# A change to a kernel

A Trainium2 kernel in Tile for eight cores. Each change is traced through the code before it is run; then its result is given, and at the end why.

## The inputs

The reference program's inputs, by name, type and shape, before any split over the cores:

~~~text
x: bfloat16 [128, 128, 256]
adj: bfloat16 [128, 128, 128]
L0_gnn_w_se: bfloat16 [3, 256]
L0_gnn_b_se: bfloat16 [3]
L0_gnn_conv1_w: bfloat16 [256, 256, 1]
L0_gnn_bn1_g: bfloat16 [256]
L0_gnn_bn1_b: bfloat16 [256]
L0_gnn_bn1_m: bfloat16 [256]
L0_gnn_bn1_v: bfloat16 [256]
L0_gnn_conv2_w: bfloat16 [256, 256, 17]
L0_gnn_bn2_g: bfloat16 [256]
L0_gnn_bn2_b: bfloat16 [256]
L0_gnn_bn2_m: bfloat16 [256]
L0_gnn_bn2_v: bfloat16 [256]
L0_gnn_w_msg: bfloat16 [256, 256]
L0_gnn_b_msg: bfloat16 [256]
L0_gnn_w_ih: bfloat16 [768, 512]
L0_gnn_b_ih: bfloat16 [768]
L0_gnn_w_hh: bfloat16 [768, 256]
L0_gnn_b_hh: bfloat16 [768]
L1_gnn_W1: bfloat16 [5, 256, 512]
L1_gnn_b1: bfloat16 [5, 512]
L1_gnn_W2: bfloat16 [5, 512, 256]
L1_gnn_b2: bfloat16 [5, 256]
L1_gnn_fusion_w: bfloat16 [5]
~~~

## The kernel

This version passes the check below. Parts that the changes do not touch are left out, as marked.

~~~python
import numpy as np
import ml_dtypes
import concourse.bass as bass
import concourse.tile as tile
from concourse import mybir
from concourse.replica_groups import get_cc_xor_peer_info
BF = mybir.dt.bfloat16
F32 = mybir.dt.float32
ALU = mybir.AluOpType
ACT = mybir.ActivationFunctionType
AX = mybir.AxisListType
RG = [list(range(8))]
EPS = 1e-5
GROUPS = [list(range(25)), list(range(9)), [0, 9, 10, 11, 12, 13, 14],
          [6, 7, 8, 12, 13, 14], [3, 4, 5, 9, 10, 11]]
GN = [25, 9, 7, 6, 6]
GOFF = [0, 100, 136, 164, 188, 212]
NC_ = 212
def input_shard_spec():
    ax = ("core_a", "core_b", "hbm")
    return {"x": (ax, None, None), "adj": (ax, None, None)}
def _tables():
# ... lines 23 to 36 left out
    t["eye32"] = np.tile(np.eye(32), (4, 1))
# ... lines 38 to 42 left out
    gid = np.array([g for g in range(1, 5) for _ in range(4 * GN[g])])
    g1[:112] = (gid[:, None] == gid[None, :])
    for g in range(1, 5):
        g1[111 + g] = gid == g
# ... lines 47 to 62 left out
def kernel(tc, ins, outs):
    nc = tc.nc
    x, adj, out = ins["x"], ins["adj"], outs[0]
    MM, TR = nc.tensor.matmul, nc.tensor.transpose
    tab_np, toff = _tables()
# ... lines 68 to 70 left out
    with st:
        P = st.enter_context(tc.sbuf_pool(name="persist", bufs=1))
        C_cm = tc.sbuf_pool(name="conv", bufs=1)
        pp = tp = st.enter_context(tc.psum_pool(name="pp", bufs=8))
        tab = P.tile([128, tab_np.shape[1]], BF, name="tab")
        nc.sync.dma_start(out=tab[:, 0:128], in_=tab_d[:, 0:128])
        def T(k):
            o, w = toff[k]
            return tab[:, o:o + w]
        ident = T("ident")
        C = st.enter_context(C_cm)
        C2 = st.enter_context(tc.sbuf_pool(name="conv2", bufs=1))
        CW = st.enter_context(tc.sbuf_pool(name="cwork", bufs=2))
        nat_cm = tc.sbuf_pool(name="nat", bufs=1)
        N = nat_cm.__enter__()
        xt = P.tile([128, 4, 4, 256], BF, name="xt")
        xr = x.rearrange("(j g) (c n) d -> j n (g c) d", g=4, n=32)
        for gh in range(2):
            for j in range(4):
                eng = nc.sync if j % 2 == 0 else nc.scalar
                eng.dma_start(out=xt[32 * j:32 * j + 32, 2 * gh:2 * gh + 2].rearrange("p g c d -> p (g c) d"),
                              in_=xr[j, :, 8 * gh:8 * gh + 8])
        c1_n = C2.tile([128, 2, 256], BF, name="c1_n", offset=25600)
        nc.scalar.dma_start(out=c1_n[:], in_=ins["L0_gnn_conv1_w"].rearrange("(a p) i k -> p a (i k)", p=128))
        c2_n = C2.tile([128, 2, 256, 17], BF, name="c2_n", offset=0)
        nc.scalar.dma_start(out=c2_n[:, 0], in_=ins["L0_gnn_conv2_w"][0:128])
        vecA = P.tile([14, 128], BF, name="vecA")
        vecB = P.tile([40, 128], BF, name="vecB")
        vro = {}
        r = 0
        for nm, w_, pat in (("L0_gnn_bn1_g", 2, "(a p) -> a p"), ("L0_gnn_bn1_b", 2, "(a p) -> a p"),
                            ("L0_gnn_bn1_m", 2, "(a p) -> a p"), ("L0_gnn_bn1_v", 2, "(a p) -> a p"),
                            ("L0_gnn_w_se", 6, "s (k p) -> (s k) p"),
# ... lines 104 to 107 left out
            vro[nm] = r
            src = ins[nm].rearrange(pat, p=128)
            if r < 14:
                nc.gpsimd.dma_start(out=vecA[r:r + w_, :], in_=src)
            else:
                nc.sync.dma_start(out=vecB[r - 14:r - 14 + w_, :], in_=src)
            r += w_
        adjP = P.tile([128, 4, 32], BF, name="adjP")
        ar = adj.rearrange("(j g) n m -> j n g m", g=4)
        for j in range(4):
            nc.sync.dma_start(out=adjP[32 * j:32 * j + 32], in_=ar[j, 0:32, :, 0:32])
        nc.sync.dma_start(out=tab[:, 128:], in_=tab_d[:, 128:])
        nc.sync.dma_start(out=c2_n[:, 1], in_=ins["L0_gnn_conv2_w"][128:256])
        wmsg_n = C2.tile([128, 2, 256], BF, name="wmsg_n", offset=26624)
        nc.sync.dma_start(out=wmsg_n[:], in_=ins["L0_gnn_w_msg"].rearrange("(a p) i -> p a i", p=128))
        msgb = N.tile([128, 256], BF, name="msgb")
        nc.sync.dma_start(out=msgb[:], in_=ins["L0_gnn_b_msg"].rearrange("(o d) -> o d", o=1).broadcast_to([128, 256]))
        bse = P.tile([128, 3], BF, name="bse")
        nc.sync.dma_start(out=bse[:], in_=ins["L0_gnn_b_se"].rearrange("(o d) -> o d", o=1).broadcast_to([128, 3]))
        adj_n = N.tile([128, 8, 2, 128], BF, name="adj_n")
        nc.sync.dma_start(out=adj_n[:], in_=adj.rearrange("b n m -> (b n m)").rearrange("(q p r m) -> p q r m", p=128, r=2, m=128))
        whh_n = N.tile([128, 6, 256], BF, name="whh_n")
        nc.sync.dma_start(out=whh_n[:], in_=ins["L0_gnn_w_hh"].rearrange("(a p) i -> p a i", p=128))
        wih_n = N.tile([128, 6, 512], BF, name="wih_n")
        nc.sync.dma_start(out=wih_n[:], in_=ins["L0_gnn_w_ih"].rearrange("(a p) i -> p a i", p=128))
        w1 = P.tile([128, 5, 2, 512], BF, name="w1")
        w2 = P.tile([128, 5, 4, 256], BF, name="w2")
        fw = P.tile([128, 5], BF, name="fw")
        nc.sync.dma_start(out=fw[:], in_=ins["L1_gnn_fusion_w"].rearrange("(o d) -> o d", o=1).broadcast_to([128, 5]))
        P1 = P.tile([128, 4, NC_], BF, name="P1")
        P2a = P.tile([128, 4, 100], BF, name="P2a")
        P2b = P.tile([128, 4, 112], BF, name="P2b")
        SA = P.tile([128, 4, 256], BF, name="SA")
        SB = P.tile([128, 4, 256], BF, name="SB")
        o_ones, o_g1 = toff["ones"][0], toff["g1"][0]
        b2d = ins["L1_gnn_b2"]
        nc.sync.dma_start(out=P2a[100:101], in_=tab_d[0:1, o_ones:o_ones + 100].unsqueeze(1).broadcast_to([1, 4, 100]))
        nc.sync.dma_start(out=P2b[112:116], in_=tab_d[112:116, o_g1:o_g1 + 112].unsqueeze(1).broadcast_to([4, 4, 112]))
        nc.sync.dma_start(out=SA[100:101], in_=b2d[0:1, :].unsqueeze(1).broadcast_to([1, 4, 256]))
        nc.sync.dma_start(out=SB[112:116], in_=b2d[1:5, :].unsqueeze(1).broadcast_to([4, 4, 256]))
        mhalf = P.tile([128, 20], F32, name="mhalf")
        nc.gpsimd.memset(mhalf[:], -0.5)
        def rsqrt_eps(dst, var, n, shape_tmp):
            t = P.tile([128, n], F32, name=shape_tmp)
            nc.vector.tensor_scalar(out=t[:], in0=var, scalar1=EPS, scalar2=None, op0=ALU.add)
            return nc.gpsimd.tensor_tensor(out=dst, in0=t[:], in1=mhalf[:, 0:n], op=ALU.pow)
        c1p = C.tile([128, 2, 16, 4, 36], BF, name="c1p")
        nc.vector.memset(c1p[:, :, :, :, 0:2], 0.0)
        nc.vector.memset(c1p[:, :, :, :, 34:36], 0.0)
        AL = N.tile([128, 16, 32], BF, name="AL")
        AR = N.tile([128, 16, 32], BF, name="AR")
# ... lines 159 to 162 left out
        flip = [0]
        def evac(dst, src):
            flip[0] ^= 1
            if flip[0]:
                nc.vector.tensor_copy(dst, src)
            else:
                nc.scalar.copy(dst, src)
        def wtrans_unit(nat, na, w, k0, kk, ev=evac):
            ps = pp.tile([128, kk, na * 128], BF, name="wps", tag="pp")
            for k in range(kk):
                for a in range(na):
                    TR(ps[:, k, 128 * a:128 * a + 128], nat[:, a, 128 * (k0 + k):128 * (k0 + k) + 128], ident)
            ev(w[:, k0:k0 + kk, :], ps[:])
        hT = P.tile([128, 2, 16, 128], BF, name="hT")
        st6 = P.tile([128, 16, 6], F32, name="st6")
        mv = P.tile([128, 16, 2], F32, name="mv")
        rstd = P.tile([128, 16], F32, name="rstd")
        nmr = P.tile([128, 16], F32, name="nmr")
        xn = C2.tile([128, 4, 4, 256], BF, name="xn", offset=17408)
        hTv = hT[:].rearrange("p k (h j e) (c n) -> p k h e j c n", h=2, e=2, n=32)
        c1T = P.tile([128, 2, 256], BF, name="c1T")
        wmT = P.tile([128, 2, 256], BF, name="wmT")
        vT = P.tile([128, 54], F32, name="vT")
        bni = P.tile([128, 4], F32, name="bni")
        bsc = P.tile([128, 4], F32, name="bsc")
        bbi = P.tile([128, 4], F32, name="bbi")
        brz = P.tile([128, 4], F32, name="brz")
        wse = P.tile([128, 3, 2], BF, name="wse")
# ... lines 191 to 194 left out
        c2T = C.tile([128, 2, 17, 256], BF, name="c2T")
        ET = mybir.EngineType
        rts = [P.tile([128, 4], F32, name=f"rt{g}") for g in range(4)]
        def ln_stats(g):
            gs = slice(4 * g, 4 * g + 4)
            for c in range(4):
                nc.vector.bn_stats(out=st6[:, 4 * g + c, :], in_=xt[:, g, c, :])
            for c in range(4):
                nc.vector.bn_aggr(out=mv[:, 4 * g + c, :], in_=st6[:, 4 * g + c, :])
            nc.vector.tensor_scalar(out=rts[g][:], in0=mv[:, gs, 1], scalar1=EPS, scalar2=None, op0=ALU.add)
            nc.gpsimd.tensor_tensor(out=rstd[:, gs], in0=rts[g][:], in1=mhalf[:, 0:4], op=ALU.pow)
            if g < 3:
                nc.vector.tensor_scalar(out=nmr[:, gs], in0=mv[:, gs, 0], scalar1=-1.0, scalar2=None, op0=ALU.mult)
                nc.gpsimd.tensor_tensor(out=nmr[:, gs], in0=nmr[:, gs], in1=rstd[:, gs], op=ALU.mult)
        def ln_apply(g):
            for c in range(4):
                i = 4 * g + c
                if g < 3:
                    nc.scalar.activation(out=xn[:, g, c, :], in_=xt[:, g, c, :], func=ACT.Relu, bias=nmr[:, i:i + 1],
                                         scale=rstd[:, i:i + 1])
                else:
                    nc.vector.tensor_scalar(out=xn[:, g, c, :], in0=xt[:, g, c, :], scalar1=mv[:, i, 0:1],
                                            scalar2=rstd[:, i:i + 1], op0=ALU.subtract, op1=ALU.mult)
        def ln_trans(g):
            ps = pp.tile([128, 2, 4, 128], BF, name="tps", tag="pp")
            for c in range(4):
                for k in range(2):
                    TR(ps[:, k, c, :], xn[:, g, c, 128 * k:128 * k + 128], ident)
            return ps
        def ln_evac(g, ps):
            for k in range(2):
                nc.vector.tensor_scalar(out=hTv[:, k, g // 2, g % 2], in0=ps[:, k].rearrange("p c (j n) -> p j c n", n=32),
                                        scalar1=0.0, scalar2=None, op0=ALU.max)
        def bn_pow(i):
            v = vro[("L0_gnn_bn1_v", "L0_gnn_bn2_v")[i]]
            rsqrt_eps(bni[:, 2 * i:2 * i + 2], vT[:, v:v + 2], 2, f"bnt{i}")
        def bn_consts(i):
            q = ("L0_gnn_bn1_", "L0_gnn_bn2_")[i]
            sl = slice(2 * i, 2 * i + 2)
            vv = lambda nm: vT[:, vro[q + nm]:vro[q + nm] + 2]
            nc.vector.tensor_mul(bsc[:, sl], bni[:, sl], vv("g"))
            nc.vector.tensor_mul(bbi[:, sl], bsc[:, sl], vv("m"))
            nc.vector.tensor_sub(bbi[:, sl], vv("b"), bbi[:, sl])
        def conv1_unit(m, h, jp):
            b0 = 8 * h + 4 * jp
            ps = pp.tile([128, 4, 128], F32, name="c1ps", tag="pp")
            for k in range(2):
                MM(ps[:], c1T[:, k, 128 * m:128 * m + 128], hT[:, k, b0:b0 + 4, :], start=k == 0, stop=k == 1)
            return nc.scalar.activation(out=c1p[:, m, b0:b0 + 4, :, 2:34].rearrange("p b f s -> p b s f"),
                                        in_=ps[:].rearrange("p b (s f) -> p b s f", f=4), func=ACT.Relu,
                                        bias=bbi[:, m:m + 1], scale=bsc[:, m:m + 1])
        c2u = [(k, t0) for k in range(2) for t0 in range(0, 17, 4)]
        def c2_unit(eng):
            k, t0 = c2u.pop(0)
            tn = min(4, 17 - t0)
            ps = pp.tile([128, tn, 256], BF, name="c2ps", tag="pp")
            for t in range(tn):
                for a in range(2):
                    TR(ps[:, t, 128 * a:128 * a + 128], c2_n[:, a, 128 * k:128 * k + 128, t0 + t], ident)
            if eng is nc.scalar:
                nc.scalar.copy(c2T[:, k, t0:t0 + tn, :], ps[:])
            else:
                nc.vector.tensor_copy(c2T[:, k, t0:t0 + tn, :], ps[:])
        with tc.manual_schedule(engines={ET.PE, ET.Pool, ET.DVE, ET.Activation}):
            ln_stats(0)
            wtrans_unit(c1_n, 2, c1T, 0, 2, nc.scalar.copy)
            ps = pp.tile([128, 64], BF, name="vps", tag="pp")
            TR(ps[:, 0:14], vecA[:], ident[0:14, 0:14])
            ln_stats(1)
            nc.vector.tensor_copy(vT[:, 0:14], ps[:, 0:14])
# ... lines 265 to 275 left out
            nc.vector.tensor_copy(wse[:], vT[:, vro["w_se"]:vro["w_se"] + 6].rearrange("p (s k) -> p s k", k=2))
            conv1_unit(0, 0, 0)
            pg2 = ln_trans(2)
            conv1_unit(0, 0, 1)
            ln_apply(3)
            ln_evac(2, pg2)
            pg3 = ln_trans(3)
            conv1_unit(1, 0, 0)
            conv1_unit(1, 0, 1)
            ln_evac(3, pg3)
            ps = pp.tile([128, 64], BF, name="vps", tag="pp")
            TR(ps[:, 0:40], vecB[:], ident[0:40, 0:40])
            nc.vector.tensor_copy(vT[:, 14:54], ps[:, 0:40])
            bn_pow(1)
        front = tc.manual_schedule(engines={ET.PE, ET.Pool, ET.DVE, ET.Activation})
        front.__enter__()
        msg = N.tile([128, 16, 256], BF, name="msg")
        def msg_unit(q):
            ps = pp.tile([128, 2, 256], F32, name="mps", tag="pp")
            for i in range(2):
                b = 2 * q + i
                for k in range(2):
                    MM(ps[:, i, :], hT[:, k, b, :], wmT[:, k, :], start=k == 0, stop=k == 1)
            mt = msg[:, 2 * q:2 * q + 2, :]
            nc.vector.tensor_tensor(out=mt, in0=ps[:], in1=msgb[:].unsqueeze(1).broadcast_to([128, 2, 256]), op=ALU.add)
            nc.scalar.activation(out=mt, in_=mt, func=ACT.Relu)
        def s_unit():
            sps = pp.tile([128, 16, 3], F32, name="sps", tag="pp")
            for b in range(16):
                for k in range(2):
                    MM(sps[:, b, :], hT[:, k, b, :], wse[:, :, k], start=k == 0, stop=k == 1)
            yield
            sf = N.tile([128, 16, 3], F32, name="sf")
            nc.vector.tensor_tensor(out=sf[:], in0=sps[:], in1=bse[:].unsqueeze(1).broadcast_to([128, 16, 3]), op=ALU.add)
            yield
            nc.vector.tensor_copy(AR[:, :, 0:3], sf[:])
            yield
            nc.vector.tensor_scalar_mul(AL[:, :, 0:3], AR[:, :, 0:3], 2.0)
            s2 = N.tile([128, 16, 3], F32, name="s2")
            nc.vector.tensor_mul(s2[:], AR[:, :, 0:3], AR[:, :, 0:3])
            yield
            sq = N.tile([128, 16], F32, name="sq")
            nc.vector.reduce_sum(out=sq[:], in_=s2[:], axis=AX.X)
            yield
            sqh = AR[:, :, 5]
            nc.vector.tensor_copy(sqh, sq[:])
            yield
            sql = N.tile([128, 16], F32, name="sql")
            nc.vector.tensor_sub(sql[:], sq[:], sqh)
            yield
            nc.vector.tensor_copy(AR[:, :, 6], sql[:])
            yield
            nc.vector.tensor_scalar_mul(AL[:, :, 3:5], AR[:, :, 5:7], -1.0)
            yield
        ALT = N.tile([128, 4, 128], BF, name="ALT")
        ART = N.tile([128, 4, 128], BF, name="ART")
        E = N.tile([128, 4, 4, 128], BF, name="E")
        At = N.tile([128, 16, 128], BF, name="At")
        nmpT = P.tile([128, 2, 16, 128], BF, name="nmpT")
        def al_unit():
            ps = pp.tile([128, 2, 4, 128], BF, name="aps", tag="pp")
            for q, src in enumerate((AL, AR)):
                for g in range(4):
                    TR(ps[:, q, g, :], src[:, 4 * g:4 * g + 4, :], ident)
            nc.vector.tensor_copy(ALT[:], ps[:, 0])
            nc.scalar.copy(ART[:], ps[:, 1])
        def dist_unit(j):
            ps = pp.tile([128, 4, 128], F32, name="eps", tag="pp")
            sl = slice(32 * j, 32 * j + 32)
            for g in range(4):
                MM(ps[:, g, :], ALT[sl, g, :], ART[sl, g, :], start=True, stop=True, tile_position=(32 * j, 0))
            nc.scalar.activation(out=E[:, :, j, :], in_=ps[:], func=ACT.Exp)
        last_at = [None]
        def adj_unit(h):
            ps = pp.tile([128, 4, 2, 128], BF, name="adps", tag="pp")
            for q in range(4):
                for r in range(2):
                    TR(ps[:, q, r, :], adj_n[:, 2 * q + h, r, :], ident)
            for r in range(2):
                last_at[0] = nc.vector.tensor_mul(
                    At[:, 8 * h:8 * h + 8, :].rearrange("p b (n r) -> p r b n", r=2)[:, r],
                    E[:, 2 * h:2 * h + 2].rearrange("p g j (n r) -> p r (g j) n", r=2)[:, r],
                    ps[:, :, r, :].rearrange("p q (b n) -> p q b n", b=2))
        def nmp_unit(q, k):
            ps = pp.tile([128, 4, 128], F32, name="nps", tag="pp")
            for i in range(4):
                b = 4 * q + i
                MM(ps[:, i, :], msg[:, b, 128 * k:128 * k + 128], At[:, b, :], start=True, stop=True)
            evac(nmpT[:, k, 4 * q:4 * q + 4, :], ps[:])
        wihT = P.tile([128, 4, 768], BF, name="wihT")
        whhT = P.tile([128, 2, 768], BF, name="whhT")
        sel = T("sel")
        adjE = N.tile([128, 4, 32], BF, name="adjE")
        t5 = N.tile([128, 5, 4, 32], BF, name="t5")
        deg = N.tile([128, 20], F32, name="deg")
        dz = N.tile([128, 20], F32, name="dz")
        dinv = N.tile([128, 20], F32, name="dinv")
        Bn = N.tile([128, 20, 32], BF, name="Bn")
        BD = N.tile([128, 20, 4, 32], BF, name="BD")
        nw1 = P.tile([128, 1], F32, name="nw1")
        fe = P.tile([128, 5], F32, name="fe")
        nw0 = fe[:, 0:1]
        def deg_unit():
            nc.vector.tensor_tensor(out=adjE[:], in0=adjP[:], in1=T("eye32").unsqueeze(1).broadcast_to([128, 4, 32]), op=ALU.add)
            nc.vector.tensor_tensor(out=t5[:], in0=adjE[:].unsqueeze(1).broadcast_to([128, 5, 4, 32]),
                                    in1=T("pmask").rearrange("p (a m) -> p a m", m=32).unsqueeze(2).broadcast_to([128, 5, 4, 32]),
                                    op=ALU.mult)
            nc.vector.reduce_sum(out=deg[:], in_=t5[:].rearrange("p a g m -> p (a g) m"), axis=AX.X)
            nc.vector.tensor_scalar(out=dz[:], in0=deg[:], scalar1=0.0, scalar2=None, op0=ALU.is_equal)
            nc.vector.tensor_add(deg[:], deg[:], dz[:])
            nc.gpsimd.tensor_tensor(out=dinv[:], in0=deg[:], in1=mhalf[:], op=ALU.pow)
        def bd_unit():
            with tc.issue_after(last_at[0].ins):
                nc.vector.tensor_scalar(out=dz[:], in0=dz[:], scalar1=-1.0, scalar2=1.0, op0=ALU.mult, op1=ALU.add)
                nc.vector.tensor_mul(dinv[:], dinv[:], dz[:])
                nc.vector.tensor_tensor(out=Bn[:], in0=t5[:].rearrange("p a g m -> p (a g) m"),
                                        in1=dinv[:].unsqueeze(2).broadcast_to([128, 20, 32]), op=ALU.mult)
                for j in range(4):
                    nc.vector.tensor_scalar(out=BD[:, :, j, :], in0=Bn[:], scalar1=T("bmask")[:, j:j + 1], scalar2=None, op0=ALU.mult)
                fmx = N.tile([128, 1], F32, name="fmx")
                nc.vector.reduce_max(out=fmx[:], in_=fw[:], axis=AX.X)
                nfm = N.tile([128, 1], F32, name="nfm")
                nc.vector.tensor_scalar_mul(nfm[:], fmx[:], -1.0)
                nc.scalar.activation(out=fe[:], in_=fw[:], func=ACT.Exp, bias=nfm[:, 0:1])
                fs = N.tile([128, 1], F32, name="fs")
                nc.vector.reduce_sum(out=fs[:], in_=fe[:], axis=AX.X)
                fr = N.tile([128, 1], F32, name="fr")
                nc.vector.reciprocal(fr[:], fs[:])
                nc.vector.tensor_scalar(out=fe[:], in0=fe[:], scalar1=fr[:, 0:1], scalar2=None, op0=ALU.mult)
                fi = N.tile([128, 5], F32, name="fi")
                nc.vector.tensor_mul(fi[:], fe[:], T("ind"))
                nc.vector.reduce_sum(out=nw1[:], in_=fi[:], axis=AX.X)
        def p1_unit(hf):
            dv3 = dinv[:].rearrange("p (a g) -> p a g", g=4)
            ps = pp.tile([128, 2, 256], F32, name="p1ps", tag="pp")
            for i in range(2):
                for a in range(5):
                    MM(ps[:, i, GOFF[a]:GOFF[a + 1]], BD[:, 4 * a + 2 * hf + i, :, :], sel[:, GOFF[a]:GOFF[a + 1]],
                       start=True, stop=True)
            for a in range(5):
                w_ = GOFF[a + 1] - GOFF[a]
                nc.vector.tensor_tensor(out=P1[:, 2 * hf:2 * hf + 2, GOFF[a]:GOFF[a + 1]], in0=ps[:, :, GOFF[a]:GOFF[a + 1]],
                                        in1=dv3[:, a, 2 * hf:2 * hf + 2].unsqueeze(2).broadcast_to([128, 2, w_]), op=ALU.mult)
        def p2_unit():
            ps = pp.tile([128, 4, 128], F32, name="p2ps", tag="pp")
            for g in range(4):
                MM(ps[0:100, g, 0:100], sel[:, 0:100], P1[:, g, 0:100], start=True, stop=True)
            nc.scalar.copy(P2a[0:100], ps[0:100, :, 0:100])
            ps = pp.tile([128, 4, 128], F32, name="p3ps", tag="pp")
            for g in range(4):
                MM(ps[0:112, g, 0:112], sel[:, 100:212], P1[:, g, 100:212], start=True, stop=True)
            nc.vector.tensor_tensor(out=P2b[0:112], in0=ps[0:112, :, 0:112],
                                    in1=T("g1")[0:112].unsqueeze(1).broadcast_to([112, 4, 112]), op=ALU.mult)
        xcT = P.tile([128, 2, 16, 128], BF, name="xcT")
        V, G = nc.vector, nc.gpsimd
        lo, hi = slice(0, 35), slice(1, 36)
        foff = {nm: 20480 + 2304 * i for i, nm in enumerate(
            ("E11", "E31", "E10", "E30", "F12", "F32", "F11", "F31", "F13", "F33"))}
        FT = {}
        def X(f, h):
            return c1p[:, :, 8 * h:8 * h + 8, f, :]
        def ftile(nm):
            if nm not in FT:
                FT[nm] = C2.tile([128, 2, 16, 36], BF, name=nm, offset=foff[nm])
            return FT[nm]
        def fsub(nm, h, a, b, w, eng):
            eng.tensor_tensor(out=ftile(nm)[:, :, 8 * h:8 * h + 8, 0:w], in0=a, in1=b, op=ALU.subtract)
        def fh(nm, h):
            return ftile(nm)[:, :, 8 * h:8 * h + 8, :]
        def f_e11(h): fsub("E11", h, X(2, h), X(3, h), 36, G)
        def f_e31(h): fsub("E31", h, X(0, h)[..., hi], X(3, h)[..., lo], 35, G)
        def f_e10(h): fsub("E10", h, X(0, h), X(1, h), 36, G)
        def f_e30(h): fsub("E30", h, X(2, h), X(1, h), 36, G)
        def f_12(h): fsub("F12", h, X(1, h)[..., lo], X(3, h)[..., lo], 35, V)
        def f_32(h): fsub("F32", h, X(1, h)[..., hi], X(3, h)[..., lo], 35, V)
        def f_11(h): fsub("F11", h, fh("E10", h)[..., lo], fh("E11", h)[..., lo], 35, V)
        def f_31(h): fsub("F31", h, fh("E10", h)[..., hi], fh("E11", h)[..., lo], 35, V)
        def f_13(h): fsub("F13", h, fh("E30", h)[..., lo], fh("E31", h)[..., lo], 35, V)
        def f_33(h): fsub("F33", h, fh("E30", h)[..., hi], fh("E31", h)[..., lo], 35, V)
        fname = {(1, 2): "F12", (3, 2): "F32", (2, 1): "E11", (1, 1): "F11", (3, 1): "F31", (2, 3): "E31",
                 (1, 3): "F13", (3, 3): "F33"}
        wt = c2T[:, :, 0:16, :].rearrange("p k (a t) o -> p t k a o", t=4)
        Wt = {(1, 1): wt[:, 0], (1, 3): wt[:, 1], (3, 1): wt[:, 2], (3, 3): wt[:, 3]}
        woff = {"w21": 0, "w23": 4096, "w22": 8192, "w12": 12288, "w32": 16384}
        def wadd(j, a, b, eng, ks=(0, 1)):
            nm = f"w{j[0]}{j[1]}"
            if j not in Wt:
                Wt[j] = C2.tile([128, 2, 4, 256], BF, name=nm, offset=woff[nm])[:]
            for k in ks:
                eng.tensor_tensor(out=Wt[j][:, k], in0=a[:, k], in1=b[:, k], op=ALU.add)
        def prod(h, j1, j0):
            ps = pp.tile([128, 2, 8, 32], F32, name="cps", tag="pp")
            hs = slice(8 * h, 8 * h + 8)
            for m in range(2):
                f = X(3, h) if (j1, j0) == (2, 2) else fh(fname[j1, j0], h)
                ops = [(Wt[j1, j0][:, k, a, 128 * m:128 * m + 128], f[:, k, :, a:a + 32])
                       for k in range(2) for a in range(4)]
                if j1 != 2 and j0 != 2:
                    q = (j1 - 1) + (j0 - 1) // 2
                    ops += [(c2T[:, k, 16, 128 * m:128 * m + 128], c1p[:, k, hs, q, 4:36]) for k in range(2)]
                for i, (l, r_) in enumerate(ops):
                    MM(ps[:, m], l, r_, start=i == 0, stop=i == len(ops) - 1)
            return ps
        def wtile(nm):
            return CW.tile([128, 2, 8, 32], F32, name=nm, bufs=1 if nm[0] == "w" else 2)
        hph = hT[:].rearrange("p k b (s f) -> p f k b s", f=4)
        xph = xcT[:].rearrange("p k b (s f) -> p f k b s", f=4)
        def conv2(h):
            hs = slice(8 * h, 8 * h + 8)
            def scaled_add(out, ps, t):
                for m in range(2):
                    V.scalar_tensor_tensor(out=out[:, m], in0=ps[:, m], scalar=bsc[:, 2 + m:3 + m], in1=t[:, m],
                                           op0=ALU.mult, op1=ALU.add)
            ps = prod(h, 2, 2)
            a22 = wtile("a22")
            for m in range(2):
                nc.scalar.activation(out=a22[:, m], in_=ps[:, m], func=ACT.Copy, scale=bsc[:, 2 + m:3 + m])
            yield
            ws = {}
            for j0 in (1, 3):
                q0 = (j0 - 1) // 2
                ps = prod(h, 2, j0)
                vq = wtile("vq")
                scaled_add(vq, ps, a22)
                for q1 in range(2):
                    ws[q1, q0] = wtile(f"w{q1}{q0}")
                    G.tensor_tensor(out=ws[q1, q0][:], in0=vq[:], in1=hph[:, 2 * q1 + q0, :, hs], op=ALU.add)
                yield
            for j1 in (1, 3):
                q1 = (j1 - 1) // 2
                ps = prod(h, j1, 2)
                for q0 in range(2):
                    scaled_add(ws[q1, q0], ps, ws[q1, q0])
                yield
                for j0 in (1, 3):
                    q0 = (j0 - 1) // 2
                    ps = prod(h, j1, j0)
                    y = ws[q1, q0]
                    scaled_add(y, ps, y)
                    for m in range(2):
                        nc.scalar.activation(out=xph[:, 2 * q1 + q0, m, hs], in_=y[:, m], func=ACT.Relu, bias=bbi[:, 2 + m:3 + m])
                    yield
        def run(gen, n=99):
            for _ in range(n):
                if next(gen, gen) is gen:
                    return
        def wsums(ks):
            wadd((2, 1), wt[:, 0], wt[:, 2], V, ks)
            wadd((2, 3), wt[:, 1], wt[:, 3], V, ks)
            wadd((2, 2), Wt[2, 1], Wt[2, 3], V, ks)
        sg = s_unit()
        run(sg, 1)
        f_e11(0)
        f_e31(0)
        c2_unit(nc.vector)
        run(sg, 2)
        conv1_unit(0, 1, 0)
        c2_unit(nc.vector)
        run(sg, 2)
        deg_unit()
        conv1_unit(0, 1, 1)
        c2_unit(nc.vector)
        run(sg, 1)
        bn_consts(1)
        run(sg, 1)
        conv1_unit(1, 1, 0)
        c2_unit(nc.scalar)
        run(sg, 1)
        conv1_unit(1, 1, 1)
        c2_unit(nc.vector)
        run(sg)
        wtrans_unit(wmsg_n, 2, wmT, 0, 2, nc.scalar.copy)
        c2_unit(nc.vector)
        c2_unit(nc.scalar)
        wsums((0,))
        c2_unit(nc.vector)
        c2_unit(nc.scalar)
        c2_unit(nc.vector)
        al_unit()
        nc.scalar.dma_start(out=w1[:], in_=ins["L1_gnn_W1"].rearrange("g (k p) e -> p g k e", p=128))
        nc.scalar.dma_start(out=w2[:], in_=ins["L1_gnn_W2"].rearrange("g (k p) e -> p g k e", p=128))
        wsums((1,))
        for j in range(4):
            dist_unit(j)
        wadd((1, 2), wt[:, 0], wt[:, 1], G)
        cA = conv2(0)
        run(cA, 1)
        front.__exit__(None, None, None)
        st.enter_context(tc.manual_schedule(engines={ET.PE, ET.Pool}))
        f_e10(0)
        f_12(0)
        nc.vector.tensor_add(brz[:], vT[:, vro["L0_gnn_b_ih"]:vro["L0_gnn_b_ih"] + 4],
                             vT[:, vro["L0_gnn_b_hh"]:vro["L0_gnn_b_hh"] + 4])
        adj_unit(0)
        msg_unit(0)
        run(cA, 1)
        msg_unit(1)
        msg_unit(2)
        msg_unit(3)
        run(cA, 1)
        f_e30(0)
        f_32(0)
        f_11(0)
        adj_unit(1)
        wadd((3, 2), wt[:, 2], wt[:, 3], G)
        for k in range(2):
            wtrans_unit(whh_n, 6, whhT, k, 1)
        run(cA, 1)
        bd_unit()
        f_13(0)
        for k in range(2):
            wtrans_unit(wih_n, 6, wihT, k, 1)
        run(cA, 1)
        f_31(0)
        for k in range(2, 4):
            wtrans_unit(wih_n, 6, wihT, k, 1)
        for k in range(2):
            nmp_unit(0, k)
        run(cA, 1)
        f_33(0)
        f_e11(1)
        f_e31(1)
        for k in range(2):
            nmp_unit(1, k)
        msg_unit(4)
        run(cA, 1)
        p1_unit(0)
        msg_unit(5)
        f_e10(1)
        f_e30(1)
        run(cA, 1)
        msg_unit(6)
        msg_unit(7)
        p1_unit(1)
        f_12(1)
        f_32(1)
        run(cA)
        for q in range(2, 4):
            for k in range(2):
                nmp_unit(q, k)
        p2_unit()
        for f in (f_11, f_13, f_31, f_33):
            f(1)
        nat_cm.__exit__(None, None, None)
        W = tc.sbuf_pool(name="work", bufs=2, reuse_waits="tile")
        W = st.enter_context(W)
        L = st.enter_context(tc.sbuf_pool(name="late", bufs=1, reuse_waits="tile"))
        D = st.enter_context(tc.tile_pool(name="obuf", bufs=1, space=bass.MemoryType.DRAM))
        pieces = [(0, 1, 1), (0, 0, 1), (0, 2, 1), (0, 3, 1), (1, 1, 1), (1, 0, 1), (1, 2, 1), (1, 3, 1)]
        obs = [D.tile([32, 2 * n, 32, 256], BF, name=f"ob{i}") for i, (h, c, n) in enumerate(pieces)]
# ... lines 626 to 628 left out
        def gather_out(i, fin):
            h, c, n = pieces[i]
            ob = obs[i]
            for arm in tc.SwitchCoreId([ET.Pool, ET.SP], n=128):
                r = arm.logical % 8
                if r:
                    peer = get_cc_xor_peer_info(arm.logical, r, node_id_4=arm.node_id_4)
                    cc.remote_dma(ob[4 * r:4 * r + 4].rearrange("j e n d -> j n e d"), fin,
                                  remote_sem=cc.sems[i], pid=peer.peer_pid, routing_id=peer.peer_routing_id,
                                  dma_engine_mask=peer.peer_dma_mask)
                else:
                    cc.wait_entry_barrier(synchronizes=[ob[:]])
                    for e in range(2):
                        for q in range(n):
                            c_ = c + q
                            nc.sync.dma_start(out=own[:, 2 * h + e, 32 * c_:32 * c_ + 32], in_=fin[:, e * n + q, :])
                    cnt = sum(get_cc_xor_peer_info(arm.logical + q, q, node_id_4=arm.node_id_4).peer_dma_mask.bit_count()
                              for q in range(1, 8))
                    cc.wait_inc(cc.sems[i], cnt, acquire=[ob[:]])
                    nc.sync.dma_start(out=ov[4:, 2 * h:2 * h + 2, 32 * c:32 * (c + n)].rearrange("q g n d -> q g (n d)"),
                                      in_=ob[4:].rearrange("q (g e) n d -> q g (e n d)", g=2))
        oTs = {}
        def gates(h, c, n, m):
            hs = slice(8 * h, 8 * h + 8)
            ns = slice(32 * c, 32 * (c + n))
            if m == 0:
                oTs[h, c] = W.tile([128, 2, 2, n, 4, 32], BF, name=f"oT{n}")
            oT = oTs[h, c]
            rhs = [xcT[:, 0, hs, ns], xcT[:, 1, hs, ns], nmpT[:, 0, hs, ns], nmpT[:, 1, hs, ns]]
            hh = [hT[:, 0, hs, ns], hT[:, 1, hs, ns]]
            def gate(off, ih, wh):
                ps = pp.tile([128, 8, 32 * n], F32, name="gps", tag="pp")
                o = off + 128 * m
                ops = []
                if wh:
                    ops += [(whhT[:, k, o:o + 128], hh[k]) for k in range(2)]
                if ih:
                    ops += [(wihT[:, k, o:o + 128], rhs[k]) for k in (2, 3, 0, 1)]
                for q, (l, r_) in enumerate(ops):
                    MM(ps[:], l, r_, start=q == 0, stop=q == len(ops) - 1)
                return ps
            w_ = lambda nm, dt: W.tile([128, 8, 32 * n], dt, name=f"{nm}{n}")
            pr = gate(0, True, True)
            rr = w_("rr", BF)
            nc.scalar.activation(out=rr[:], in_=pr[:], func=ACT.Sigmoid, bias=brz[:, m:m + 1])
            yield
            pn = gate(512, False, True)
            t1 = w_("t1", F32)
            nc.vector.scalar_tensor_tensor(out=t1[:], in0=pn[:], scalar=bhn[:, m:m + 1], in1=rr[:],
                                           op0=ALU.add, op1=ALU.mult)
            yield
            pi = gate(512, True, False)
            nc.vector.tensor_add(t1[:], pi[:], t1[:])
            nn = w_("nn", BF)
            nc.scalar.activation(out=nn[:], in_=t1[:], func=ACT.Tanh, bias=bin_[:, m:m + 1])
            dd = w_("dd", BF)
            nc.vector.tensor_sub(dd[:], hh[m], nn[:])
# ... lines 686 to 695 left out
        def finish(h, c, n):
            oT = oTs[h, c]
            ps = pp.tile([128, 2, n, 256], BF, name="ops", tag="pp")
# ... lines 699 to 703 left out
            if c == 0:
                x1s[h] = L.tile([128, 2, 256], F32, name="x1f")
                nc.vector.tensor_add(x1s[h][:], ps[:, :, 0], xt[:, 2 * h:2 * h + 2, 0])
                q0 = 1
            if n > q0:
                fin = W.tile([128, 2, n - q0, 256], BF, name=f"fin{n - q0}")
                nc.vector.tensor_add(fin[:], ps[:, :, q0:], xt[:, 2 * h:2 * h + 2, c + q0:c + n])
                return fin[:].rearrange("p e q d -> p (e q) d")
        def l1(h):
            x1f = x1s[h]
            gs = [2 * h, 2 * h + 1]
            s6 = L.tile([128, 2, 6], F32, name="s6")
            m2 = L.tile([128, 2, 2], F32, name="m2")
            rs = L.tile([128, 2], F32, name="rs")
# ... lines 718 to 721 left out
            nm = L.tile([128, 2], F32, name="nm")
            nc.vector.scalar_tensor_tensor(out=nm[:], in0=m2[:, :, 0], scalar=-1.0, in1=rs[:], op0=ALU.mult, op1=ALU.mult)
            h2 = L.tile([128, 2, 256], BF, name="h2")
# ... lines 725 to 728 left out
            hm = L.tile([128, 2, 2, NC_], BF, name="hm")
            H1 = L.tile([128, 4, 2, NC_], BF, name="H1")
            S2T = L.tile([128, 2, 2, NC_], BF, name="S2T")
            for k in range(2):
                ps = pp.tile([128, 2, NC_], F32, name="hmps", tag="pp")
# ... lines 734 to 737 left out
            for a in range(5):
                w_ = GOFF[a + 1] - GOFF[a]
                cs = slice(GOFF[a], GOFF[a + 1])
                for em in range(4):
                    ps = pp.tile([128, 2, w_], F32, name="h1ps", tag="pp")
# ... lines 743 to 752 left out
            for a in range(5):
                w_ = GOFF[a + 1] - GOFF[a]
                cs = slice(GOFF[a], GOFF[a + 1])
                ps = pp.tile([128, 2, 2, w_], F32, name="s2ps", tag="pp")
# ... lines 757 to 761 left out
            fin0 = L.tile([128, 2, 256], BF, name="fin0")
            x1s[h, "fin"] = fin0
            ra, rb = {}, {}
            def trans(e):
                g = gs[e]
                ps = pp.tile([128, 2, 256], BF, name="stps", tag="pp")
                for k in range(2):
                    TR(ps[0:100, 0, 128 * k:128 * k + 128], S2T[:, k, e, 0:100], ident)
                    TR(ps[0:112, 1, 128 * k:128 * k + 128], S2T[:, k, e, 100:212], ident)
                nc.vector.tensor_copy(SA[0:100, g, :], ps[0:100, 0])
                nc.scalar.copy(SB[0:112, g, :], ps[0:112, 1])
            def mix(e):
                g = gs[e]
                p2 = pp.tile([128, 2, 256], F32, name="m2ps", tag="pp")
                MM(p2[0:100, 0, :], P2a[0:101, g, :], SA[0:101, g, :], start=True, stop=True)
                MM(p2[0:112, 1, :], P2b[0:116, g, :], SB[0:116, g, :], start=True, stop=True)
                ra[e] = L.tile([128, 256], BF, name=f"ra{e}")
                rb[e] = L.tile([128, 256], BF, name=f"rb{e}")
                nc.scalar.activation(out=ra[e][0:100], in_=p2[0:100, 0, :], func=ACT.Relu, scale=nw0[0:100])
                nc.vector.tensor_scalar(out=rb[e][0:112], in0=p2[0:112, 1, :], scalar1=nw1[0:112], scalar2=0.0,
                                        op0=ALU.mult, op1=ALU.max)
            def scat(e):
                p3 = pp.tile([128, 256], F32, name="scps", tag="pp")
                MM(p3[:], T("scat0")[0:100, :], ra[e][0:100], start=True, stop=False)
                MM(p3[:], T("scat1")[0:112, :], rb[e][0:112], start=False, stop=True)
                nc.vector.tensor_add(fin0[:, e, :], p3[:], x1f[:, e, :])
# ... lines 788 to 797 left out
        def send(h, c, fin):
            gather_out(idx[h, c], fin)
# ... lines 800 to 876 left out
~~~

## The check

Each version is built for the chip and then run in the instruction-level simulator with its race detector on. The run must end, and the outputs must be finite and agree with the reference within bounds. A version can fail by a data race, a semaphore race, a deadlock, NaN or inf, wrong values, a read of memory that it has not written, or a refusal by the build. The simulator fills memory that was never written with NaN and refuses most reads of bytes that still belong to an earlier tile. Tile gives a tile its slot at its first write; tiles of one tag take their slots in the order in which the code first writes them, while other ready work may be reordered; a deadlock over slots is found when the kernel is built.

## Change 1, to the kernel above

~~~diff
--- before.py
+++ after.py
@@ -94,6 +94,7 @@
         nc.scalar.dma_start(out=c1_n[:], in_=ins["L0_gnn_conv1_w"].rearrange("(a p) i k -> p a (i k)", p=128))
         c2_n = C2.tile([128, 2, 256, 17], BF, name="c2_n", offset=0)
         nc.scalar.dma_start(out=c2_n[:, 0], in_=ins["L0_gnn_conv2_w"][0:128])
+        nc.sync.dma_start(out=c2_n[:, 1], in_=ins["L0_gnn_conv2_w"][128:256])
         vecA = P.tile([14, 128], BF, name="vecA")
         vecB = P.tile([40, 128], BF, name="vecB")
         vro = {}
@@ -117,7 +118,6 @@
         for j in range(4):
             nc.sync.dma_start(out=adjP[32 * j:32 * j + 32], in_=ar[j, 0:32, :, 0:32])
         nc.sync.dma_start(out=tab[:, 128:], in_=tab_d[:, 128:])
-        nc.sync.dma_start(out=c2_n[:, 1], in_=ins["L0_gnn_conv2_w"][128:256])
         wmsg_n = C2.tile([128, 2, 256], BF, name="wmsg_n", offset=26624)
         nc.sync.dma_start(out=wmsg_n[:], in_=ins["L0_gnn_w_msg"].rearrange("(a p) i -> p a i", p=128))
         msgb = N.tile([128, 256], BF, name="msgb")
@@ -243,18 +243,17 @@
             return nc.scalar.activation(out=c1p[:, m, b0:b0 + 4, :, 2:34].rearrange("p b f s -> p b s f"),
                                         in_=ps[:].rearrange("p b (s f) -> p b s f", f=4), func=ACT.Relu,
                                         bias=bbi[:, m:m + 1], scale=bsc[:, m:m + 1])
-        c2u = [(k, t0) for k in range(2) for t0 in range(0, 17, 4)]
-        def c2_unit(eng):
-            k, t0 = c2u.pop(0)
-            tn = min(4, 17 - t0)
-            ps = pp.tile([128, tn, 256], BF, name="c2ps", tag="pp")
-            for t in range(tn):
+        def c2_unit(eng, k, r):
+            ps = pp.tile([128, 4 if r < 4 else 2, 256], BF, name="c2ps", tag="pp")
+            for t in range(4 if r < 4 else 2):
                 for a in range(2):
-                    TR(ps[:, t, 128 * a:128 * a + 128], c2_n[:, a, 128 * k:128 * k + 128, t0 + t], ident)
+                    kk, tap = (k, r + 4 * t) if r < 4 else (t, 16)
+                    TR(ps[:, t, 128 * a:128 * a + 128], c2_n[:, a, 128 * kk:128 * kk + 128, tap], ident)
+            dst = c2T[:, k, r:16:4, :] if r < 4 else c2T[:, :, 16, :]
             if eng is nc.scalar:
-                nc.scalar.copy(c2T[:, k, t0:t0 + tn, :], ps[:])
+                nc.scalar.copy(dst, ps[:])
             else:
-                nc.vector.tensor_copy(c2T[:, k, t0:t0 + tn, :], ps[:])
+                nc.vector.tensor_copy(dst, ps[:])
         with tc.manual_schedule(engines={ET.PE, ET.Pool, ET.DVE, ET.Activation}):
             ln_stats(0)
             wtrans_unit(c1_n, 2, c1T, 0, 2, nc.scalar.copy)
@@ -442,9 +441,9 @@
             eng.tensor_tensor(out=ftile(nm)[:, :, 8 * h:8 * h + 8, 0:w], in0=a, in1=b, op=ALU.subtract)
         def fh(nm, h):
             return ftile(nm)[:, :, 8 * h:8 * h + 8, :]
-        def f_e11(h): fsub("E11", h, X(2, h), X(3, h), 36, G)
+        def f_e11(h): fsub("E11", h, X(2, h), X(3, h), 36, G if h else V)
         def f_e31(h): fsub("E31", h, X(0, h)[..., hi], X(3, h)[..., lo], 35, G)
-        def f_e10(h): fsub("E10", h, X(0, h), X(1, h), 36, G)
+        def f_e10(h): fsub("E10", h, X(0, h), X(1, h), 36, G if h else V)
         def f_e30(h): fsub("E30", h, X(2, h), X(1, h), 36, G)
         def f_12(h): fsub("F12", h, X(1, h)[..., lo], X(3, h)[..., lo], 35, V)
         def f_32(h): fsub("F32", h, X(1, h)[..., hi], X(3, h)[..., lo], 35, V)
@@ -486,34 +485,51 @@
                 for m in range(2):
                     V.scalar_tensor_tensor(out=out[:, m], in0=ps[:, m], scalar=bsc[:, 2 + m:3 + m], in1=t[:, m],
                                            op0=ALU.mult, op1=ALU.add)
+            ws = {}
+            if h == 0:
+                for j1, j0 in ((1, 1), (3, 1), (1, 3), (3, 3)):
+                    q1, q0 = (j1 - 1) // 2, (j0 - 1) // 2
+                    ps = prod(h, j1, j0)
+                    ws[q1, q0] = wtile(f"w{q1}{q0}")
+                    scaled_add(ws[q1, q0], ps, hph[:, 2 * q1 + q0, :, hs])
+                    yield
             ps = prod(h, 2, 2)
             a22 = wtile("a22")
             for m in range(2):
                 nc.scalar.activation(out=a22[:, m], in_=ps[:, m], func=ACT.Copy, scale=bsc[:, 2 + m:3 + m])
             yield
-            ws = {}
             for j0 in (1, 3):
                 q0 = (j0 - 1) // 2
                 ps = prod(h, 2, j0)
                 vq = wtile("vq")
                 scaled_add(vq, ps, a22)
                 for q1 in range(2):
+                    if h == 0:
+                        y = ws[q1, q0]
+                        G.tensor_tensor(out=y[:], in0=vq[:], in1=y[:], op=ALU.add)
+                        continue
                     ws[q1, q0] = wtile(f"w{q1}{q0}")
                     G.tensor_tensor(out=ws[q1, q0][:], in0=vq[:], in1=hph[:, 2 * q1 + q0, :, hs], op=ALU.add)
                 yield
             for j1 in (1, 3):
                 q1 = (j1 - 1) // 2
                 ps = prod(h, j1, 2)
+                def relu(q0):
+                    for m in range(2):
+                        nc.scalar.activation(out=xph[:, 2 * q1 + q0, m, hs], in_=ws[q1, q0][:, m], func=ACT.Relu,
+                                             bias=bbi[:, 2 + m:3 + m])
                 for q0 in range(2):
                     scaled_add(ws[q1, q0], ps, ws[q1, q0])
+                    if h == 0:
+                        relu(q0)
                 yield
+                if h == 0:
+                    continue
                 for j0 in (1, 3):
                     q0 = (j0 - 1) // 2
                     ps = prod(h, j1, j0)
-                    y = ws[q1, q0]
-                    scaled_add(y, ps, y)
-                    for m in range(2):
-                        nc.scalar.activation(out=xph[:, 2 * q1 + q0, m, hs], in_=y[:, m], func=ACT.Relu, bias=bbi[:, 2 + m:3 + m])
+                    scaled_add(ws[q1, q0], ps, ws[q1, q0])
+                    relu(q0)
                     yield
         def run(gen, n=99):
             for _ in range(n):
@@ -524,92 +540,88 @@
             wadd((2, 3), wt[:, 1], wt[:, 3], V, ks)
             wadd((2, 2), Wt[2, 1], Wt[2, 3], V, ks)
         sg = s_unit()
+        cA = conv2(0)
+        last = [None]
+        c2_unit(nc.vector, 0, 0)
+        c2_unit(nc.scalar, 1, 0)
+        c2_unit(nc.vector, 0, 4)
+        f_e10(0)
+        f_e11(0)
+        f_11(0)
         run(sg, 1)
-        f_e11(0)
+        conv1_unit(0, 1, 0)
+        c2_unit(nc.vector, 0, 2)
+        f_31(0)
         f_e31(0)
-        c2_unit(nc.vector)
-        run(sg, 2)
-        conv1_unit(0, 1, 0)
-        c2_unit(nc.vector)
-        run(sg, 2)
-        deg_unit()
+        run(cA, 1)
+        c2_unit(nc.scalar, 1, 2)
         conv1_unit(0, 1, 1)
-        c2_unit(nc.vector)
-        run(sg, 1)
         bn_consts(1)
-        run(sg, 1)
+        f_e30(0)
+        run(cA, 1)
+        c2_unit(nc.vector, 0, 1)
+        f_13(0)
         conv1_unit(1, 1, 0)
-        c2_unit(nc.scalar)
-        run(sg, 1)
+        c2_unit(nc.scalar, 1, 1)
+        run(sg, 3)
         conv1_unit(1, 1, 1)
-        c2_unit(nc.vector)
+        run(cA, 1)
+        f_33(0)
+        c2_unit(nc.vector, 0, 3)
+        run(sg, 3)
+        c2_unit(nc.scalar, 1, 3)
+        wadd((1, 2), wt[:, 0], wt[:, 1], G)
+        run(cA, 1)
+        wsums((0,))
+        wtrans_unit(wmsg_n, 2, wmT, 0, 2, nc.scalar.copy)
         run(sg)
-        wtrans_unit(wmsg_n, 2, wmT, 0, 2, nc.scalar.copy)
-        c2_unit(nc.vector)
-        c2_unit(nc.scalar)
-        wsums((0,))
-        c2_unit(nc.vector)
-        c2_unit(nc.scalar)
-        c2_unit(nc.vector)
+        wsums((1,))
         al_unit()
         nc.scalar.dma_start(out=w1[:], in_=ins["L1_gnn_W1"].rearrange("g (k p) e -> p g k e", p=128))
         nc.scalar.dma_start(out=w2[:], in_=ins["L1_gnn_W2"].rearrange("g (k p) e -> p g k e", p=128))
-        wsums((1,))
-        for j in range(4):
-            dist_unit(j)
-        wadd((1, 2), wt[:, 0], wt[:, 1], G)
-        cA = conv2(0)
+        for q in range(2):
+            msg_unit(q)
         run(cA, 1)
         front.__exit__(None, None, None)
         st.enter_context(tc.manual_schedule(engines={ET.PE, ET.Pool}))
-        f_e10(0)
-        f_12(0)
         nc.vector.tensor_add(brz[:], vT[:, vro["L0_gnn_b_ih"]:vro["L0_gnn_b_ih"] + 4],
                              vT[:, vro["L0_gnn_b_hh"]:vro["L0_gnn_b_hh"] + 4])
-        adj_unit(0)
-        msg_unit(0)
+        for j in range(4):
+            dist_unit(j)
+        for k in range(2):
+            wtrans_unit(whh_n, 6, whhT, k, 1)
+        deg_unit()
         run(cA, 1)
-        msg_unit(1)
         msg_unit(2)
         msg_unit(3)
+        adj_unit(0)
+        wadd((3, 2), wt[:, 2], wt[:, 3], G)
         run(cA, 1)
-        f_e30(0)
+        for k in range(2):
+            wtrans_unit(wih_n, 6, wihT, k, 1)
+        f_12(0)
         f_32(0)
-        f_11(0)
         adj_unit(1)
-        wadd((3, 2), wt[:, 2], wt[:, 3], G)
         for k in range(2):
-            wtrans_unit(whh_n, 6, whhT, k, 1)
+            nmp_unit(0, k)
         run(cA, 1)
         bd_unit()
-        f_13(0)
-        for k in range(2):
-            wtrans_unit(wih_n, 6, wihT, k, 1)
-        run(cA, 1)
-        f_31(0)
+        f_e11(1)
+        f_e31(1)
         for k in range(2, 4):
             wtrans_unit(wih_n, 6, wihT, k, 1)
         for k in range(2):
-            nmp_unit(0, k)
-        run(cA, 1)
-        f_33(0)
-        f_e11(1)
-        f_e31(1)
-        for k in range(2):
             nmp_unit(1, k)
-        msg_unit(4)
-        run(cA, 1)
-        p1_unit(0)
-        msg_unit(5)
+        run(cA)
         f_e10(1)
         f_e30(1)
-        run(cA, 1)
-        msg_unit(6)
-        msg_unit(7)
-        p1_unit(1)
         f_12(1)
         f_32(1)
-        run(cA)
+        for q in range(4, 8):
+            msg_unit(q)
+            if q == 5:
+                p1_unit(0)
+        p1_unit(1)
         for q in range(2, 4):
             for k in range(2):
                 nmp_unit(q, k)
~~~

### Trace

1. The diff, hunk by hunk.
- DMA hunks: the load of `c2_n[:, 1]` moves earlier on the sync queue. Same tile, same source.
- `c2_unit`: takes `(eng, k, r)`; each unit now covers taps r, r+4, r+8, r+12, or tap 16 for both k. Touches `c2_n`, a `pp` slot and `c2T`.
- `f_e11`, `f_e10`: half 0 moves from Pool to the vector engine. Touches `E11`, `E10` in `C2`.
- `conv2`: for h = 0 the four odd products come first and seed `ws`; (2,2), (2,j0) and (j1,2) follow; a `relu` helper is added. Touches `w00` to `w11`, `vq`, `a22`, PSUM, `xcT`.
- The driver sequence is reordered: `f_e10(0)`, `f_e11(0)`, `f_11(0)` and four products now precede `wsums`, the `wmsg_n` transposes and `al_unit`; `dist_unit`, `deg_unit`, `msg_unit` and others move.

2. The moved `c2_n` load. The tile is [2, 256, 17] bf16 = 17408 bytes at `offset=0`, and the two loads write separate halves. The readers are `c2_unit` transposes, all later in the text, and Tile tracks that dependency. The move only changes queue position on sync.

3. `c2_unit` indices. `wt` is `"p k (a t) o -> p t k a o"` with t = 4, so `wt[:, 0]` holds taps 0, 4, 8, 12.
- Unit r = 0: t = 0..3 reads taps 0, 4, 8, 12 and writes `c2T[:, k, 0:16:4, :]`, four rows. It matches.
- r = 3: taps 3, 7, 11, 15 into `3:16:4`. It matches.
- r = 4: t = 0, 1 becomes kk, tap 16, and the destination `c2T[:, :, 16, :]` is [128, 2, 256], as is the PSUM tile.
The PSUM tile is at most 4 × 256 × 2 = 2048 bytes, one bank. The nine calls are (0,0), (1,0), (0,4), (0,2), (1,2), (0,1), (1,1), (0,3), (1,3): every tap is covered.

4. Are the weights written before each odd product? Product (1,1) needs r = 0 for both k and tap 16: the first three units. (3,1) uses `wt[:, 2]`: (0,2) precedes the first `run(cA, 1)` and (1,2) precedes the second. (1,3) uses r = 1, issued before the third run. (3,3) uses r = 3, issued before the fourth. The weights are in order.

5. Feature operands of the first four products. F11 comes from E10 and E11, F31 from the same, F13 and F33 from E30 and E31. In the text `f_31(0)` precedes the first run, `f_e31(0)` too, `f_e30(0)` the second, `f_13(0)` the third product, `f_33(0)` the fourth. By names, all sources are written first. Placement in memory remains.

6. Fixed offsets in `C2`, in bytes per partition.
- `c2_n`: 0 to 17408.
- `xn`: `offset=17408`, 4 × 4 × 256 × 2 = 8192, to 25600.
- `c1_n`: `offset=25600`, 2 × 256 × 2 = 1024, to 26624.
- `wmsg_n`: `offset=26624`, 1024, to 27648.
- Features: 2 × 16 × 36 × 2 = 2304 each from 20480. E11 20480 to 22784; E31 22784 to 25088; E10 25088 to 27392; E30 27392 to 29696; F12 29696 to 32000, and the rest higher.
So E10 covers the tail of `xn`, all of `c1_n`, and 26624 to 27392 of `wmsg_n`. E30 covers 27392 to 27648 of `wmsg_n`.

7. Who must finish before E10 can take its bytes? `xn` is last read by `ln_trans(3)` in the earlier block, and `c1_n` by `wtrans_unit(c1_n, ...)` at its start. Both lie ahead. `wmsg_n` is written by an early sync DMA and read by `wtrans_unit(wmsg_n, 2, wmT, 0, 2, nc.scalar.copy)`. In the old text that call stood before `front.__exit__`, and `f_e10(0)` stood after it. In the new text `f_e10(0)` is the first feature call, and the `wmsg_n` transposes come after four `run(cA, 1)` calls.

8. Can the order adjust itself? Both calls sit inside `front = tc.manual_schedule(engines={ET.PE, ET.Pool, ET.DVE, ET.Activation})`, so the tensor and vector streams keep the written order. Following them:
- Vector: evacuation of c2 (0,0) and (0,4), then the E10 write of `f_e10(0)`, then E11, then F11.
- Tensor: c2 units, `sps` matmuls, conv1 (0,1,0), c2 (0,2), then the matmuls of `prod(0, 1, 1)`, whose moving operand is `fh("F11", 0)`; three more products; then the `wmsg_n` transposes.
The E10 write needs `wmsg_n` released. The release depends on all accessors of `wmsg_n`, the transposes included. The transposes stand behind `prod(0, 1, 1)` on the tensor queue. That product needs F11, and F11 stands behind E10 on the vector queue and reads it. The ring is closed.

9. Could E10 take the bytes before `wmsg_n` does? The first write of `wmsg_n` is its sync DMA near the top. It has no compute source and its queue is not one of the manual engines, whereas E10 needs the conv1 outputs and the release of `xn`. `wmsg_n` therefore holds its bytes long before. Even the opposite order would leave `wmsg_n` waiting for E10's last reader while F11 and F31 proceed; E10's half 1, `f_e10(1)`, is written far later through the same `FT` tile, so `wmT` could not be made in time for the `msg_unit` calls that precede it on the tensor queue. That order is stuck as well.

10. E30 repeats the fault: `f_e30(0)` on Pool needs 27392 to 27648, and F13 from it feeds the third product, again ahead of the `wmsg_n` transposes.

11. Remaining places. The added weight sums w12 (12288 to 16384), w21, w23, w22 and w32 overlie `c2_n`, and all come after the last `c2_unit` in the text: no ring there. `conv2(0)` yields 4 + 1 + 2 + 2; (2,2) runs after `wsums((1,))`, (1,2) after `f_12(0)`, (3,2) after `wadd((3, 2), ...)`. `scaled_add(ws, ps, hph[...])` has one PSUM input and one SBUF input on the vector engine, which the Trainium skill's PSUM page allows (at most one tensor input from PSUM). The Pool add `vq + y` is SBUF only, as GpSimd needs. `relu` is called before q1 changes. The sums are algebraically the same.

12. PSUM slots before the ring: c2 ×3, `sps`, conv1, c2, then the product is the seventh `pp` tile of this stretch with eight slots. `sps` is held until `run(sg, 3)`, one slot only. No separate trouble is needed for the failure.

13. Weighing. The left-out lines (265 to 275 and `_tables` among them) do not contain the moved `wmsg_n` call, which is printed. The ring through E10, F11, `prod(0, 1, 1)` and the `wmsg_n` transposes exists on every schedule that keeps the manual order. No value is computed before it is met, because slots are assigned at build time. The forecast is a deadlock over the bytes of `wmsg_n`, found when the kernel is built.

Verdict before the run: it deadlocks (chance of passing: 4 in 100).

### Result

The version deadlocked.

~~~text
concourse.bass_interp.DeadlockException: Deadlock detected!
Tile E30_494 (needed by I-495, InstTensorTensor from kernel.py::441) is waiting for a slot of tag 'offset=27392 bytes=2304 bufs=1 align_bytes=32' of pool 'conv2' (bufs=1); live tiles on the bytes of that tag's free slots: wmsg_n_148.
Tile E10_396 (needed by I-397, InstTensorTensor from kernel.py::441) is waiting for a slot of tag 'offset=25088 bytes=2304 bufs=1 align_bytes=32' of pool 'conv2' (bufs=1); live tiles on the bytes of that tag's free slots: wmsg_n_148.
If tiles on the same bytes must be live at the same time, give one of them other bytes, for example with offset= or a larger ring window.
Core 0, ins I-399, InstTensorTensor from kernel.py::441 deadlocked waiting for instruction I-397, InstTensorTensor from kernel.py::441 to start in instruction I-399
Core 0, ins I-401, InstTensorTensor from kernel.py::441 deadlocked waiting for instruction I-399, InstTensorTensor from kernel.py::441 to complete in instruction I-401
Core 0, ins I-448, InstTensorCopy from kernel.py::256 deadlocked waiting for instruction I-401, InstTensorTensor from kernel.py::441 to start in instruction I-448
Core 0, ins I-450, InstTensorTensor from kernel.py::441 deadlocked waiting for instruction I-448, InstTensorCopy from kernel.py::256 to start in instruction I-450
Core 0, ins I-454, InstMatmult from kernel.py::476 deadlocked waiting for instruction I-401, InstTensorTensor from kernel.py::441 to complete in instruction I-454
Core 0, ins I-455, InstMatmult from kernel.py::476 deadlocked waiting for instruction I-401, InstTensorTensor from kernel.py::441 to complete in instruction I-455
Core 0, ins I-455, InstMatmult from kernel.py::476 deadlocked
~~~

## Trying a fix

Steps 6 to 8 and 10 found this ring: `E10_396` and `E30_494` wait for `wmsg_n_148`; I-397 is E10, I-399 E11, I-401 F11 and I-454 the first product. Their order is intended, so `wmsg_n` should move. Separately, the first `scaled_add` reads `bsc[:, 2:4]` before `bn_consts(1)` writes it; that call must precede it.

~~~diff
--- before.py
+++ after.py
@@ -119,5 +119,5 @@
             nc.sync.dma_start(out=adjP[32 * j:32 * j + 32], in_=ar[j, 0:32, :, 0:32])
         nc.sync.dma_start(out=tab[:, 128:], in_=tab_d[:, 128:])
-        wmsg_n = C2.tile([128, 2, 256], BF, name="wmsg_n", offset=26624)
+        wmsg_n = C2.tile([128, 2, 256], BF, name="wmsg_n", offset=29696)
         nc.sync.dma_start(out=wmsg_n[:], in_=ins["L0_gnn_w_msg"].rearrange("(a p) i -> p a i", p=128))
         msgb = N.tile([128, 256], BF, name="msgb")
@@ -554,8 +554,8 @@
         f_31(0)
         f_e31(0)
+        bn_consts(1)
         run(cA, 1)
         c2_unit(nc.scalar, 1, 2)
         conv1_unit(0, 1, 1)
-        bn_consts(1)
         f_e30(0)
         run(cA, 1)
~~~

At 29696 to 30720 `wmsg_n` shares bytes only with F12 among the printed tiles, and `f_12(0)` follows its transposes, so E10 and E30 no longer wait for it. The pool does not grow. `bn_consts(1)` needs only `vT` and the earlier `bn_pow(1)`, so its new place closes no ring. The remaining risks are an unprinted tile on the new bytes and a slot ring in the reordered work; both look small. Chance of passing: 87 in 100.

The patched version passed the check.

The run confirms that the two edits together pass the check; the patched version was not run on a chip. Moving `wmsg_n` to 29696 cures the ring and keeps the early products. It gives up only free placement of F12, which must now wait for the `wmsg_n` transposes, already written ahead of `f_12(0)`. The move of `bn_consts(1)` rests on the code: no run tested it alone.

## Why change 1 failed

Tile gives a tile no bytes until the tile living there is released, after all its accessors; the message shows that wait. Before the change the `wmsg_n` transposes stood ahead of `f_e10(0)` and `f_e30(0)`, so the release hung on neither feature. The scalar fault has a rule of its own: a value must be written ahead of its reader in the text, because Tile orders a read only after writes already traced.

On a chip. The build stops while the instructions are being ordered, so no program exists and nothing reaches a chip.

The trace in hindsight. The forecast of a deadlock was right. Steps 6 to 8 decided it: the byte ranges, the last reader of `wmsg_n`, and the ring through F11. Step 10's ring through E30 holds too.

Step 9's opposite order cannot arise: of overlapping tiles placed by offset, Tile keeps the first writes in program order, and the load of `wmsg_n` is written first.

One fault was missed. The first product's `scaled_add` reads `bsc[:, 2 + m:3 + m]`, while the failing version calls `bn_consts(1)`, the writer of those columns, only after `conv1_unit(0, 1, 1)`. An earlier call cannot stand in the left-out lines 265 to 275, since `bn_pow(1)`, whose result it uses, comes after them. Step 11 checked that instruction's tensor inputs but not its scalar. The patched version moves `bn_consts(1)` ahead of the product; the build of the failing version stopped before this fault could show.

To carry over. When a reorder moves the first write of a tile with a fixed `offset=`, list every tile on those bytes whose first write stands earlier in the text, and check that the last use of each stands, on its in-order engine, ahead of whatever depends on the new write. When a product moves earlier, check the writers of its scalar operands as well as of its tensors.
